# A change to a kernel

A Trainium2 kernel in raw Bass. Each change is traced through the code before it is run; then its result is given, and at the end why.

## The inputs

The reference program's inputs, by name, type and shape:

~~~text
x: float32 [32, 128, 128]
ctx_1024: float32 [32, 128, 128]
mask_1_bf0: bool [1]
mask_BxS2_fk0: float32 [32, 128]
L0_xattn_Wq: float32 [128, 128]
L0_xattn_Wk: float32 [128, 128]
L0_xattn_Wv: float32 [128, 128]
L0_xattn_Wo: float32 [128, 128]
L0_ffn_g1: float32 [128]
L0_ffn_be1: float32 [128]
L0_ffn_mix_w: float32 [128, 128]
L0_ffn_mix_b: float32 [128]
L0_ffn_g2: float32 [128]
L0_ffn_be2: float32 [128]
L0_ffn_router_w: float32 [128, 8]
L0_ffn_w1: float32 [8, 128, 512]
L0_ffn_b1: float32 [8, 512]
L0_ffn_w2: float32 [8, 512, 128]
L0_ffn_b2: float32 [8, 128]
L1_xattn_Wq: float32 [128, 128]
L1_xattn_Wk: float32 [128, 128]
L1_xattn_Wv: float32 [128, 128]
L1_xattn_Wo: float32 [128, 128]
L1_ffn_w1: float32 [512, 128]
L1_ffn_b1: float32 [512]
L1_ffn_w2: float32 [128, 512]
L1_ffn_b2: float32 [128]
L2_xattn_Wq: float32 [128, 128]
L2_xattn_bq: float32 [128]
L2_xattn_Wk: float32 [8, 128]
L2_xattn_bk: float32 [8]
L2_xattn_Wv: float32 [8, 128]
L2_xattn_bv: float32 [8]
L2_xattn_Wo: float32 [128, 128]
L2_xattn_bo: float32 [128]
L2_ffn_m1: float32 [128, 64]
L2_ffn_m2: float32 [64, 8, 64]
L2_ffn_mb: float32 [8, 64]
L2_ffn_w1: float32 [128, 8, 64]
L2_ffn_w2: float32 [64, 8, 128]
L2_ffn_b2: float32 [128]
L3_xattn_w_input: float32 [1, 128]
L3_xattn_dot_scale: float32 [128]
L3_ffn_Wg: float32 [8, 128]
L3_ffn_W1: float32 [8, 128, 512]
L3_ffn_W2: float32 [8, 256, 128]
~~~

## The kernel

This version passes the check below. Parts that the changes do not touch are left out, as marked.

~~~python
import concourse.bass as bass
from concourse import mybir
from contextlib import ExitStack
F32 = mybir.dt.float32
F32R = mybir.dt.float32r
BF16 = mybir.dt.bfloat16
F16 = mybir.dt.float16
FP8 = mybir.dt.float8e4
U32 = mybir.dt.uint32
ALU = mybir.AluOpType
ACT = mybir.ActivationFunctionType
AX = mybir.AxisListType
NB = 32
S = 128
D = 128
TOK = NB * S
GB = 4
GT = GB * S
HALF = GT // 2
NG = NB // GB
NH = 16
# ... lines 22 to 27 stand in the diff
CAPACITY = TOK * 2 * 5 // 4 // 8
class Steps:
    def __init__(self, eng, sem):
        self.eng, self.sem, self.base, self.n = eng, sem, 0, 0
    def start(self, base):
        self.base, self.n = base, 0
    def did(self, ins):
        ins.then_inc(self.sem, 1)
        self.n += 1
    def wait(self):
        self.eng.wait_ge(self.sem, self.base + self.n)
    def link(self, ins):
        self.did(ins)
        self.wait()
class Core:
    pass
def end_stage(nc, sems):
    nc.clear_and_free_semaphores(sems)
    nc.all_engine_barrier()
def multi_head_attention(nc, core, name, wq, wk, wv, wo, rope=False, shared_kv=None,
                         load_rest=None, experts=None):
    kd = DH if shared_kv else D
    kheads = 1 if shared_kv else NH
# ... lines 51 to 54 left out
        K1, X, Q1, V = range(4)
        K2 = Q2 = None
        PLACE = {V: 0, K1: 1, X: 3, Q1: 4}
    U = V + 1
    STATISTICS, NORMALISE = 0, 2
    def uses_at(place, g):
        return [(use, g + (1 if use == V else 2)) for use, at in PLACE.items() if at == place]
    QL, KL = (Q2, K2) if rope else (Q1, K1)
    dve_steps = 2 * (GB * 4 + GB + (2 if rope else 0) + (GB if shared_kv else 0))
    CREDIT = 2
    ctx = ExitStack()
    with ctx:
        def sb(what, shape, dt):
            return ctx.enter_context(nc.sbuf_tensor(f"{name}_{what}", shape, dt))
        def pb(what, dt=F32):
            return ctx.enter_context(nc.psum_tensor(f"{name}_{what}", [128, 2048 // mybir.dt.size(dt)], dt))
        sems = []
# ... lines 72 to 79 stand in the diff
        k_f = sb("k_f", [kd, GT], F32)
        q_f = sb("q_f", [D, GT], F32)
        raw = [sb(f"raw{i}", [D, 1, 512], F32) for i in range(2)] if experts else None
        rot_f = sb("rot_f", [D, GT], F32) if rope else None
        k_parts = sb("k_parts", [kd, 3, GT], BF16)
        q_parts = sb("q_parts", [D, 3, GT], BF16)
        split_r = sb("split_r", [D, GT], F32)
        stats = sb("stats", [S, GB, 6], F32)
        mv = sb("mv", [S, GB, 2], F32)
        rstd = sb("rstd", [S, GB], F32)
        xn = sb("xn", [S, GB, D], F32)
        xnT = sb("xnT", [D, GT], F32)
        neg_max = sb("neg_max", [S, NH], F32)
        max_r = sb("max_r", [S, NH], F32)
        max_parts = sb("max_parts", [S, 96], BF16)
        max_partsT = [sb(f"max_partsT{i}", [96, S], BF16) for i in range(2)]
        outT = sb("outT", [128, HQ, S], F32)
        rsum = sb("rsum", [S, NH], F32)
        out_n = sb("out_n", [S, D], F32)
        out_nT = sb("out_nT", [D, S], F32)
        s_bank = [pb(f"s_bank{i}") for i in range(2)]
        st_bank = [pb(f"st_bank{i}") for i in range(2)]
        pv_bank = pb("pv_bank")
        t_bank = pb("t_bank")
        wo_bank = pb("wo_bank")
        wo_bank16 = wo_bank[:, :].bitcast(BF16)
        prep_bank = pb("prep_bank")
        s_ready = sem("s_ready")
        max_done = sem("max_done")
# ... lines 109 to 114 stand in the diff
        ot_copied = sem("ot_copied")
        t4_ready = sem("t4_ready")
        o_norm = sem("o_norm")
        t1_ready = sem("t1_ready")
        ot1_copied = sem("ot1_copied")
        wo_ready = sem("wo_ready")
        x_added = sem("x_added")
        prep_ready = sem("prep_ready")
        prep_free = sem("prep_free")
        stats_done = sem("stats_done")
        rstd_done = sem("rstd_done")
        xn_done = sem("xn_done")
        k_lead = sem("k_lead")
        q_lead = sem("q_lead")
        k_split = sem("k_split")
        q_split = sem("q_split")
        kw_done = sem("kw_done")
        qw_done = sem("qw_done")
        ctx_loaded = [sem(f"ctx_loaded{i}") for i in range(2)]
        stack_loaded = [sem(f"stack_loaded{i}") for i in range(4)]
        raw_loaded = [sem(f"raw_loaded{i}") for i in range(2)]
        raw_split = sem("raw_split")
        dve_own = sem("dve_own")
        pool_own = sem("pool_own")
        fill_done = sem("fill_done")
        STACKED = 16 * 2
        def loop_of(eng):
            return eng.Fori(0, NG // 2)
        block = ctx.enter_context(nc.Block())
        @block.sync
        def _(sp):
            def load_ctx(g, p, at):
                if not (isinstance(g, int) and g < 2):
                    sp.wait_ge(prep_ready, U * (g - 1))
                sp.dma_start(ctxT[p][:, :], core.ctxT_dram[:, bass.ds(at * GT, GT)]).then_inc(ctx_loaded[p], 16)
            def store(g, p, parts, dram, split, written, again):
                sp.wait_ge(split, g + 1)
                for half in range(2):
                    to = dram[p][half].rearrange("i r t -> r i t")
                    now = parts[:, :, half * HALF:(half + 1) * HALF]
                    sp.dma_start(to[:, 0:3, :], now).then_inc(written, 16)
                    if again:
                        sp.dma_start(to[:, 3:5, :], now[:, 0:2, :]).then_inc(written, 16)
            def stack_half(g, p, half):
                slot = 2 * p + half
                if not (isinstance(g, int) and g < 2):
                    sp.wait_ge(pv_done, CREDIT + GB * g - 6 + 2 * half)
                for dest, dram, heads, step, written in ((k_stack[slot], core.k_scratch[kd], kheads, 0, kw_done),
                                                         (q_stack[slot], core.q_scratch, NH, 1, qw_done)):
                    core.settle(sp)
                    sp.wait_ge(written, 32 * (1 + step) * (g + 1))
                    rows = dram[p][half].rearrange("i (d h) t -> (i d) (h t)", h=heads)
# ... lines 167 to 173 stand in the diff
                        sp.wait_ge(raw_split, e - 1)
                    sp.dma_start(raw[p][:, :, :], experts[0][:, bass.ds(e, 1), :]).then_inc(raw_loaded[p], 16)
            def prep(g, p, nxt):
                load_ctx(g + 1, 1 - p, nxt)
                store(g, p, k_parts, core.k_scratch[kd], k_split, kw_done, False)
                store(g, p, q_parts, core.q_scratch, q_split, qw_done, True)
                for half in range(1 if isinstance(g, int) and g == NG else 2):
                    stack_half(g, p, half)
            load_ctx(0, 0, 0)
            prep(0, 0, 1)
            prep(1, 1, 2)
            if load_rest:
                load_rest(sp)
            fetch(0, 0)
            fetch(1, 1)
            with sp.Fori(0, NG // 2 - 1) as it:
                for gg in range(2):
# ... lines 191 to 206 left out
        def values(eng, g, p):
            eng.wait_ge(prep_ready, U * g + V + 1)
            if isinstance(g, int) and g == 0:
                eng.wait_ge(fill_done, 2)
            else:
                eng.wait_ge(pv_done, CREDIT + GB * (g - 1))
            core.settle(eng)
            src = prep_bank[:, :].rearrange("k (b h d) -> k b h d", b=GB, h=NH)[:, :, 0:kheads, :]
            dst = v_pad[p][:, :, :, 0:DH]
            if shared_kv:
                ins = eng.tensor_tensor(dst[:, :, 0, :], src[:, :, 0, :],
                                        shared_kv[2][:, None, :].to_broadcast([S, GB, DH]), ALU.add)
            else:
                ins = eng.copy(dst, src)
            ins.then_inc(prep_free, 1)
        def may_overwrite(eng, g, split, written, copies):
            if not (isinstance(g, int) and g == 0):
                eng.wait_ge(split, g)
                eng.wait_ge(written, 32 * copies * g)
                core.settle(eng)
# ... lines 227 to 232 stand in the diff
            for t in v_pad:
                pool.memset(t[:, :, :, DH:DH + 1], 1.0).then_inc(fill_done, 1)
            def inverse_deviation(g):
                pool.wait_ge(stats_done, g + 1)
                core.settle(pool)
                own.link(pool.tensor_scalar(rstd[:, :], mv[:, :, 1], LN_EPS, None, ALU.add))
                pool.tensor_tensor(rstd[:, :], rstd[:, :], core.minus_half[:, 0:GB], ALU.pow)\
                    .then_inc(rstd_done, 1)
            inverse_deviation(0)
            inverse_deviation(1)
            pool.wait_ge(q_split, 1)
            core.settle(pool)
            split_rest(pool, own, k_f, k_parts, kd, 1, KL, k_lead, k_split)
            split_rest(pool, own, q_f, q_parts, D, 1, QL, q_lead, q_split)
            first = own.n
            steps = 1 + 2 * 2 + (experts is not None)
# ... lines 249 to 255 left out
                        e = it * 2 + gg
                        lead, rest = (t[:, bass.ds(e, 1), :] for t in experts[1:])
                        pool.wait_ge(raw_loaded[gg], 16 * (it + 1))
                        core.settle(pool)
                        own.link(pool.tensor_copy(lead, raw[gg][:, :, :]))
                        core.settle(pool)
                        pool.tensor_tensor(rest, raw[gg][:, :, :], lead.bitcast(F32), ALU.subtract)\
                            .then_inc(raw_split, 1)
                    assert own.n == steps
        @block.scalar
        def _(act):
            scale = float(DH) ** -0.5
            def take_x(g):
                act.wait_ge(prep_ready, U * g + X + 1)
                if not (isinstance(g, int) and g == 0):
                    act.wait_ge(prep_ready, U * (g - 1) + QL + 1)
# ... lines 272 to 278 stand in the diff
                    act.wait_ge(pv_done, b + CREDIT - 1)
                act.activation(probsT[n % 2][:, c * HQ:(c + 1) * HQ, :], st_bank[c % 2][:, :].rearrange(
                    "k (a q) -> k a q", a=HQ), ACT.Exp, scale=scale).then_inc(exp_done, 1)
            def copy_out(b):
                act.wait_ge(t1_ready, START + b + 1)
                act.wait_ge(wo_ready, START + b)
                act.copy(out_nT[:, :], t_bank[:, 0:S]).then_inc(ot1_copied, 1)
            def copy_outT(b):
                act.wait_ge(pv_done, b + CREDIT)
                act.wait_ge(t4_ready, START + b)
                act.copy(outT[:, :, :].rearrange("p a q -> p (a q)"), pv_bank[:, :]).then_inc(ot_copied, 1)
            def take_projection(g, use, dst, parts, rows, bias, split, written, copies, lead):
                act.wait_ge(prep_ready, U * g + use + 1)
                core.settle(act)
                may_overwrite(act, g, split, written, copies)
                for to, done in ((dst[:, :], lead), (parts[:, 0, :], prep_free)):
                    if shared_kv:
                        ins = act.activation(to, prep_bank[0:rows, :], ACT.Identity, bias=bias)
                    else:
                        ins = act.copy(to, prep_bank[0:rows, :])
# ... lines 299 to 303 left out
                    values(act, g, p)
                elif not rope and use == K1:
                    take_projection(g, K1, k_f, k_parts, kd, shared_kv and shared_kv[1], k_split, kw_done, 1, k_lead)
                elif not rope and use == Q1:
                    take_projection(g, Q1, q_f, q_parts, D, shared_kv and shared_kv[0], q_split, qw_done, 2, q_lead)
            act.sem_inc(exp_done, CREDIT)
            act.sem_inc(ot1_copied, START)
            for g in range(2):
                for use in range(U - g):
                    take(use, g, g)
            copy_max(0, 0)
            with loop_of(act) as it:
                for n in range(2 * GB):
                    b = it * (2 * GB) + n
                    def place(j):
                        for use, g in uses_at(2 * (n % GB) + j, it * 2 + n // GB):
# ... lines 320 to 329 stand in the diff
            copy_outT(NB)
            copy_out(NB)
        @block.vector
        def _(dve):
            own = Steps(dve, dve_own)
            own.did(dve.memset(max_parts[:, :], 0.0))
            dve.sem_inc(x_added, START)
            dve.memset(pv_bank[:, :], 1.0).then_inc(pv_done, CREDIT)
            own.wait()
            def statistics(at):
                for j in range(GB):
                    own.did(dve.bn_stats(stats[:, j, :], core.x_tile(at * GB + j)))
                own.wait()
                core.settle(dve)
                for j in range(GB):
                    last = dve.bn_aggr(mv[:, j, :], stats[:, j, :])
                last.then_inc(stats_done, 1)
            def normalise(g, at):
                dve.wait_ge(rstd_done, g + 1)
                dve.wait_ge(stats_done, g + 1)
                if not (isinstance(g, int) and g == 0):
# ... lines 351 to 355 left out
            def rotate(g, use, dst, parts, split, written, copies, lead):
                first = use in (K1, Q1)
                table, into = (core.rope_cos, dst) if first else (core.rope_sin, rot_f)
# ... lines 359 to 364 left out
                if not first:
                    dve.wait_ge(prep_free, U * g + use + 1)
                    own.link(dve.tensor_tensor(dst[:, :], dst[:, :], rot_f[:, :], ALU.add))
                    dve.tensor_copy(parts[:, 0, :], dst[:, :]).then_inc(lead, 1)
                    dve.wait_ge(lead, g + 1)
            def prep(use, g, p):
                if use == V and shared_kv:
                    values(dve, g, p)
                elif rope and use in (K1, K2):
                    rotate(g, use, k_f, k_parts, k_split, kw_done, 1, k_lead)
                elif rope and use in (Q1, Q2):
                    rotate(g, use, q_f, q_parts, q_split, qw_done, 2, q_lead)
            def row_max(b, c):
                dve.wait_ge(s_ready, 4 * b + c + 1)
                dve.tensor_reduce(neg_max[:, c * HQ:(c + 1) * HQ], s_bank[c % 2][:, :].rearrange(
                    "q (a k) -> q a k", a=HQ), AX.X, ALU.max, negate=True).then_inc(max_done, 1)
            def split_max(b):
                dve.wait_ge(max_done, 4 * (b + 1))
                if not (isinstance(b, int) and b == 0):
                    dve.wait_ge(mt_ready, b)
                own.link(dve.tensor_copy(max_parts[:, 0:NH], neg_max[:, :]))
                own.link(dve.tensor_tensor(max_r[:, :], neg_max[:, :], max_parts[:, 0:NH], ALU.subtract))
                own.link(dve.tensor_copy(max_parts[:, 32:32 + NH], max_r[:, :]))
                dve.tensor_tensor(max_parts[:, 64:64 + NH], max_r[:, :], max_parts[:, 32:32 + NH],
                                  ALU.subtract).then_inc(m_split, 1)
                dve.wait_ge(m_split, b + 1)
            def divide(b):
                dve.wait_ge(t4_ready, START + b + 1)
                dve.wait_ge(t1_ready, START + b)
                out = t_bank[:, :].rearrange("q (c a v) -> q c a v", a=HQ, c=4)
                sums = rsum[:, :].rearrange("q (c a) -> q c a", c=4)
                own.link(dve.reciprocal(sums, out[:, :, :, DH]))
                dve.tensor_tensor(out_n[:, :].rearrange("q (c a d) -> q c a d", c=4, a=HQ), out[:, :, :, 0:DH],
                                  sums[:, :, :, None].to_broadcast([S, 4, HQ, DH]), ALU.mult).then_inc(o_norm, 1)
            def add_bias(b):
                if shared_kv:
                    own.did(dve.tensor_tensor(core.x_tile(b - 1), core.x_tile(b - 1), shared_kv[3], ALU.add))
            def add_x(b):
                if shared_kv:
                    own.wait()
                dve.wait_ge(wo_ready, START + b + 1)
                dve.tensor_tensor(core.x_tile(b - 1), core.x_tile(b - 1), wo_bank[:, 0:D], ALU.add)\
                    .then_inc(x_added, 1)
# ... lines 408 to 441 left out
                    add_x(b)
                    split_max(b + 2)
                    place(1)
            assert own.n == dve_steps, own.n
            own.start(head + dve_steps * (NG // 2))
            divide(NB)
            add_bias(NB)
            add_x(NB)
        @block.tensor
        def _(pe):
            def scores(b, n, c):
                slot, at = n // 2 % 4, (n % 2) * S
                if c == 0 and n % 2 == 0:
                    rounds = 1 + n // (2 * GB) + (0 if isinstance(b, int) else scores.it)
                    pe.wait_ge(stack_loaded[slot], STACKED * rounds)
                if not (isinstance(b, int) and b == 0 and c < 2):
# ... lines 458 to 477 stand in the diff
                if c == 0:
                    pe.wait_ge(ot_copied, b + 1)
                p = n // GB % 2
                for a in range(HQ):
                    h = c * HQ + a
                    last = pe.matmul(pv_bank[a * VW:(a + 1) * VW, c * S:(c + 1) * S],
                                     v_pad[p][:, n % GB, h % kheads, :], probsT[n % 2][:, h, :], start=True, stop=True)
                if c == 3:
                    last.then_inc(pv_done, 1)
            def transpose_max(b):
                pe.wait_ge(m_split, b + 1)
                if not (isinstance(b, int) and b == 0):
                    pe.wait_ge(x_added, START + b - 1)
                pe.transpose(wo_bank16[0:96, 0:S], max_parts[:, :], core.ident16[:, :]).then_inc(mt_ready, 1)
            def transpose_outT(b):
                pe.wait_ge(ot_copied, b + 1)
# ... lines 494 to 500 left out
            def project_out(b):
                pe.wait_ge(ot1_copied, START + b + 1)
                if isinstance(b, int) and b == NB:
                    pe.wait_ge(x_added, START + b)
                else:
                    pe.wait_ge(mt_copied, b + 2)
                pe.matmul(wo_bank[:, 0:D], out_nT[:, :], wo, start=True, stop=True).then_inc(wo_ready, 1)
            def prep(g, p, rounds, use):
                if not (isinstance(g, int) and U * g + use == 0):
# ... lines 510 to 527 left out
            for started in (t4_ready, t1_ready, wo_ready):
                pe.sem_inc(started, START)
            for g in range(2):
                for use in range(U - g):
                    prep(g, g, 1, use)
            for c in range(4):
                scores(0, 0, c)
            for c in range(4):
                scores(1, 1, c)
            transpose_max(0)
            with loop_of(pe) as it:
                for n in range(2 * GB):
                    b = it * (2 * GB) + n
                    scores.it = it
                    def place(j):
                        for use, g in uses_at(2 * (n % GB) + j, it * 2 + n // GB):
                            ahead = n // GB + (1 if use == V else 2)
# ... lines 545 to 556 stand in the diff
                    transpose_out(b)
                    scoresT(b, n, 3)
                    scores(b + 2, n + 2, 3)
                    place(1)
                    project_out(b)
                    probs_v(b, n, 2)
                    probs_v(b, n, 3)
            transpose_outT(NB)
            transpose_out(NB)
            project_out(NB)
    end_stage(nc, sems)
class Norm:
    def __init__(self, core, sb, sem, own, per_group=1):
        self.core, self.own, self.per = core, own, per_group
        self.stats = sb("stats", [S, GB, 6], F32)
        self.mv = sb("mv", [S, GB, 2], F32)
        self.rstd = sb("rstd", [S, GB], F32)
# ... lines 574 to 596 left out
def names(nc, ctx, name):
    def sb(what, shape, dt=F32):
        return ctx.enter_context(nc.sbuf_tensor(f"{name}_{what}", shape, dt))
    def pb(what, dt=F32):
        return ctx.enter_context(nc.psum_tensor(f"{name}_{what}", [128, 2048 // mybir.dt.size(dt)], dt))
    def sem(what):
        sem.all.append(nc.alloc_semaphore(name=f"{name}_{what}"))
        return sem.all[-1]
    sem.all = []
    return sb, pb, sem
def first(g):
    return isinstance(g, int) and g == 0
def quantised_ffn(nc, core, name, w1T, b1, wq, bq):
    FC = 4
    ctx = ExitStack()
    with ctx:
        sb, pb, sem = names(nc, ctx, name)
# ... lines 614 to 630 left out
        block = ctx.enter_context(nc.Block())
# ... lines 632 to 662 left out
        def _(act):
            def copy_xT(g, p):
                act.wait_ge(t_ready, g + 1)
                if not (isinstance(g, int) and g < 2):
                    act.wait_ge(h_ready, START + FC * (g - 1))
                act.copy(xnT[p][:, :], t_bank[:, :]).then_inc(t_copied, 1)
# ... lines 669 to 714 left out
def chosen_unit_ffn(nc, core, name, m1, m2b, w1, w2, b2, to_clear):
# ... lines 716 to 718 left out
    RUN = 8
    ctx = ExitStack()
    with ctx:
        sb, pb, sem = names(nc, ctx, name)
# ... lines 723 to 730 left out
        zeros = sb("zeros", [128, RUN * D])
# ... lines 732 to 754 left out
        ones_done = sem("ones_done")
# ... lines 756 to 758 left out
        block = ctx.enter_context(nc.Block())
        blocks = lambda t: t[:, :].rearrange("t (b w) -> t b w", b=BL)
        @block.sync
        def _(sp):
            sp.wait_ge(zeroed, 1)
            pieces = to_clear.rearrange("(n p r) d -> n p (r d)", p=128, r=RUN)
            for n in range(pieces.shape[0]):
                sp.dma_start(pieces[n], zeros[:, :]).then_inc(cleared, 16)
            sp.wait_ge(cleared, 16 * pieces.shape[0])
        @block.gpsimd
        def _(pool):
            own = Steps(pool, pool_own)
            pool.memset(zeros[:, :], 0.0).then_inc(zeroed, 1)
            pool.wait_ge(zeroed, 1)
            for n, t in enumerate(lrT):
                pool.memset(t[LR:LR + 1, :], 1.0).then_inc(ones_done, 1)
                pool.wait_ge(ones_done, n + 1)
# ... lines 776 to 784 left out
        def _(dve):
# ... lines 786 to 830 left out
            add_x(NB)
        @block.scalar
        def _(act):
            def copy_xT(g, p):
                act.wait_ge(t_ready, g + 1)
                if not (isinstance(g, int) and g < 2):
                    act.wait_ge(m_ready, GB * (g - 1))
                act.copy(xnT[p][:, :], t_bank[:, :]).then_inc(t_copied, 1)
            def copy_lr(g, p):
                act.wait_ge(lr_ready, g + 1)
                if not (isinstance(g, int) and g < 2):
                    act.wait_ge(l_ready, GB * (g - 1))
                act.copy(lrT[p][0:LR, :], t_bank[0:LR, :]).then_inc(lr_copied, 1)
            def copy_tops(b):
# ... lines 845 to 847 left out
                act.copy(topsT[:, :], o_bank16[:, 0:FC * S]).then_inc(oT_copied, 1)
# ... lines 849 to 867 left out
        def _(pe):
# ... lines 869 to 878 left out
            def logits(b, n, g):
# ... lines 880 to 882 left out
                if not (isinstance(b, int) and b < 2):
# ... lines 884 to 913 left out
            pe.wait_ge(ones_done, 2)
# ... lines 915 to 936 left out
def one_head_attention(nc, core, name, w_in, dot_scale):
    ctx = ExitStack()
    with ctx:
        sb, pb, sem = names(nc, ctx, name)
# ... lines 941 to 970 left out
        block = ctx.enter_context(nc.Block())
# ... lines 972 to 999 left out
        def _(dve):
# ... lines 1001 to 1009 left out
            def masked(g, p, rounds):
                dve.wait_ge(loaded[p], 32 * rounds)
                dve.wait_ge(a_ready, g + 1)
                if not (isinstance(g, int) and g < 2):
# ... lines 1014 to 1040 left out
        def _(act):
            def copy_xT(g):
# ... lines 1043 to 1045 left out
                act.copy(xnT[:, :], t_bank[:, :]).then_inc(t_copied, 1)
                act.wait_ge(t_copied, g + 1)
                act.activation(xsT[:, :], xnT[:, :], ACT.Copy, scale=dot_scale).then_inc(xs_done, 1)
            def exps(g, p):
                act.wait_ge(max_done, g + 1)
                if not (isinstance(g, int) and g < 2):
# ... lines 1052 to 1061 left out
            with act.Fori(0, NG // 2) as it:
                for p in range(2):
# ... lines 1064 to 1066 left out
                    act.copy(probsT[:, :], p_bank[:, :]).then_inc(p_copied, 1)
# ... lines 1068 to 1070 left out
        def _(pe):
# ... lines 1072 to 1078 left out
            def logits(g, p, rounds):
# ... lines 1080 to 1083 left out
                for j in range(GB):
                    dst = a_bank[:, j * S:(j + 1) * S]
                    pe.matmul(dst, xnT[:, j * S:(j + 1) * S], w_in, start=True, stop=False)
                    last = pe.matmul(dst, xsT[:, j * S:(j + 1) * S], ctxT[p][:, j * S:(j + 1) * S],
# ... lines 1088 to 1114 left out
def expert_ffn(nc, core, name, w1_lead, w1_rest, w2_dram, b1, router_w, dense=None, capacity=None):
# ... lines 1116 to 1120 left out
    with ctx:
        sb, pb, sem = names(nc, ctx, name)
# ... lines 1123 to 1138 left out
        pick = sb("pick", [S, 2, GB, NE])
# ... lines 1140 to 1147 left out
            before = sb("before", [S, GB + 1, NE])
# ... lines 1149 to 1176 left out
        own = Steps(None, dve_own)
# ... lines 1178 to 1180 left out
        block = ctx.enter_context(nc.Block())
# ... lines 1182 to 1211 left out
        def _(dve):
# ... lines 1213 to 1248 left out
            def top_two(src):
# ... lines 1250 to 1260 left out
                for k in range(2):
                    own.did(dve.tensor_tensor(pick[:, k, :, :], core.iota8[:, None, :].to_broadcast([S, GB, NE]),
# ... lines 1263 to 1274 left out
            def step_gates(g, at, p):
                dve.wait_ge(e_done, g + 1)
                if dense:
# ... lines 1278 to 1281 left out
                    own.link(dve.tensor_tensor(pick[:, 0, :, :], pick[:, 0, :, :], pick[:, 1, :, :], ALU.add))
                    if not (isinstance(g, int) and g < 2):
                        dve.wait_ge(y_added, CREDIT + NE * (g - 1))
                    dve.tensor_tensor(gates[p][:, :, :], pr[:, :, :], pick[:, 0, :, :], ALU.mult).then_inc(g_done, 1)
                else:
# ... lines 1287 to 1291 left out
                    own.link(dve.tensor_tensor(lg[:, :, :], pick[:, 0, :, :], pick[:, 1, :, :], ALU.add))
                    dve.tensor_copy(chosen16[:, :, :], lg[:, :, :]).then_inc(c_done, 1)
                    for k in range(2):
                        own.did(dve.tensor_tensor(pick[:, k, :, :], pick[:, k, :, :], over_e(gate2[:, k, :]), ALU.mult))
                    own.wait()
                    own.link(dve.tensor_tensor(pr[:, :, :], pick[:, 0, :, :], pick[:, 1, :, :], ALU.add))
            def step_capacity(g, at, p):
# ... lines 1299 to 1308 left out
                if not (isinstance(g, int) and g < 2):
# ... lines 1310 to 1332 left out
            def gate_values(i, e):
                if not (isinstance(i, int) and i < 2):
# ... lines 1335 to 1361 left out
        def _(act):
            def step_n(g, p):
                act.wait_ge(n_ready, g + 1)
                act.copy(nT[:, :], t_bank[:, :]).then_inc(n_copied, 1)
            def step_r(g, p):
                act.wait_ge(r_ready, g + 1)
                if not (isinstance(g, int) and g < 2):
                    act.wait_ge(h_ready, START + NE * HC * (g - 1))
                    act.wait_ge(r_split, g)
                act.copy(rT[p][:, :], t_bank[:, :])
                act.copy(r_lead[p][:, :], t_bank[:, :]).then_inc(r_copied, 1)
# ... lines 1373 to 1378 left out
            def step_gT(g, p):
                act.wait_ge(gT_ready, g + 1)
                act.copy(gatesT[:, :], t_bank[0:NE, :]).then_inc(gT_copied, 1)
            steps = {"n": step_n, "r": step_r, "exp": step_exp, "gT": step_gT}
            def activate(i, e):
                for f in range(FC):
                    act.wait_ge(h_ready, START + HC * i + f + 1)
                    if dense:
                        if f == 0 and not (isinstance(i, int) and i < 2):
# ... lines 1388 to 1407 left out
        def _(pe):
# ... lines 1409 to 1417 left out
            def step_mix(g, p):
# ... lines 1419 to 1421 left out
                for j in range(GB):
                    dst = r_bank[:, j * D:(j + 1) * D]
                    pe.matmul(dst, nT[:, j * S:(j + 1) * S], dense[4], start=True, stop=False)
                    last = pe.matmul(dst, core.ones_row[0:1, 0:S], dense[5], start=False, stop=True)
# ... lines 1426 to 1499 left out
def capacity_ffn(nc, core, name, w1_lead, w1_rest, w2_dram, router_w, capacity, slots_in, slots_out, out):
    NE, FC = 8, w2_dram.shape[2]
    RT = 8
    NR = NB // RT
    UT = 256
# ... lines 1505 to 1511 left out
    with ctx:
        sb, pb, sem = names(nc, ctx, name)
        w2 = sb("w2", [128, NE, FC, D])
        stats = sb("stats", [S, NB, 6])
        mv = sb("mv", [S, NB, 2])
        rstd = sb("rstd", [S, NB])
        xn = sb("xn", [S, NB, D])
# ... lines 1519 to 1523 left out
        pick = [sb(f"pick{i}", [S, 2, RT, NE]) for i in range(2)]
# ... lines 1525 to 1528 left out
        slot = sb("slot", [S, 2, RT])
# ... lines 1530 to 1532 left out
        index = sb("index", [S, 2, 2, NB], U32)
        diff = [sb(f"diff{i}", [S, RT]) for i in range(2)]
        share = sb("share", [S, 2, RT])
        gates = sb("gates", [S, 2, NB])
# ... lines 1537 to 1576 left out
        block = ctx.enter_context(nc.Block())
# ... lines 1578 to 1580 left out
        def _(sp):
# ... lines 1582 to 1589 left out
            sp.wait_ge(scattered, 16 * 2 * NB)
# ... lines 1591 to 1602 left out
        def _(pool):
# ... lines 1604 to 1621 left out
            for b in range(NB):
# ... lines 1623 to 1630 left out
        def _(dve):
# ... lines 1632 to 1649 left out
            def choose(c):
                picked = pick[c % 2]
                dve.wait_ge(l_ready, 2 * (c + 1))
                logits = l_bank[c % 2][:, 0:RT * NE].rearrange("t (b e) -> t b e", b=RT)
                for k, left in enumerate((logits, rest_l[:, :, :])):
# ... lines 1655 to 1667 left out
            def locate(c):
# ... lines 1669 to 1676 left out
                own.link(dve.tensor_tensor(placed[:, :, :, :], pick[c % 2][:, :, :, :],
                                           place[:, None, :, :].to_broadcast([S, 2, RT, NE]), ALU.mult))
                own.link(dve.tensor_reduce(slot[:, :, :], placed[:, :, :, :], AX.X, ALU.add))
                own.link(dve.tensor_tensor(over[:, :, :], slot[:, :, :], limit[c % 2][:, :, :], ALU.is_ge))
                own.did(dve.scalar_tensor_tensor(where[:, 0, :, :], over[:, :, :], SKIP, slot[:, :, :],
                                                 ALU.mult, ALU.add))
                own.did(dve.scalar_tensor_tensor(where[:, 1, :, :], limit[c % 2][:, :, :], -1.0, slot[:, :, :],
# ... lines 1684 to 1730 left out
            for b in range(NB):
# ... lines 1732 to 1740 left out
        def _(act):
            def copy_xn(g):
# ... lines 1743 to 1745 left out
                act.copy(xnT[g % 2][:, :], t_bank[g % 2][:, :]).then_inc(t_copied, 1)
# ... lines 1747 to 1758 left out
            def lead(u):
# ... lines 1760 to 1762 left out
                act.copy(x_lead[u % 2][:, :], t_bank[u % 2][:, 0:UT]).then_inc(lead_done, 1)
# ... lines 1764 to 1769 left out
            def copy_y(u):
# ... lines 1771 to 1773 left out
                act.copy(ye[u % BUF][:, :, :].rearrange("p j d -> p (j d)"), y_bank[u % 2][:, 0:2 * D])\
# ... lines 1775 to 1785 left out
        def _(pe):
# ... lines 1787 to 1793 left out
            def logits(g):
                c, half = g // 2, g % 2
# ... lines 1796 to 1798 left out
                for j in range(GB):
                    at = (half * GB + j) * NE
# ... lines 1801 to 1830 left out
            def hidden(u):
                e, p = u // UPE, u % 2
                pe.wait_ge(rest_done, u + 1)
                for bank, c0, free, ready in ((h_bank[p], 0, a_done, i_ready), (v_bank[p], FC, h_done, v_ready)):
                    if u >= 2:
                        pe.wait_ge(free, u - 1)
                    for f in range(FC):
                        dst = bank[:, f * UT:(f + 1) * UT]
                        w_lead = w1_lead[:, e, (c0 + f) * 128:(c0 + f + 1) * 128]
                        w_rest = w1_rest[:, e, (c0 + f) * 128:(c0 + f + 1) * 128]
                        pe.matmul(dst, w_lead, x_lead[p][:, :], start=True, stop=False)
                        pe.matmul(dst, w_lead, x_rest[p][:, :], start=False, stop=False)
                        last = pe.matmul(dst, w_rest, x_lead[p][:, :], start=False, stop=True)
# ... lines 1844 to 1865 left out
def program(nc, ap, out, stages=range(8)):
    core = Core()
    ctx = ExitStack()
    with ctx:
        def sb(what, shape, dt=F32):
            return ctx.enter_context(nc.sbuf_tensor(what, shape, dt))
        def dram(what, shape, dt):
            return nc.dram_tensor(what, shape, dt, kind="Internal").ap()
        x_sb = sb("x_sb", [S, (1 + NB + GB) * D])
        x_all = x_sb[:, D:(1 + NB) * D].rearrange("t (b d) -> t b d", d=D)
        core.x_tile = lambda b: x_sb[:, bass.ds((b + 1) * D, D)]
        core.wrapped = lambda g: g % NG
        core.x_group = lambda g: x_sb[:, bass.ds(g * GT + D, GT)]
        core.moe_steps = lambda dense: 37 if dense else 31
        settled = ctx.enter_context(nc.semaphore("settled"))
        core.settle = lambda eng: eng.sem_inc(settled, 1)
        core.ctxT_dram, core.ctx_dram, core.mask_dram = ap["ctxT"], ap["ctx"], ap["mask"]
        core.q_scratch = [dram(f"q_scratch{i}", (2, 5, D, HALF), BF16) for i in range(2)]
        core.k_scratch = {n: [dram(f"k_scratch{n}_{i}", (2, 3, n, HALF), BF16) for i in range(2)] for n in (D, DH)}
# ... lines 1885 to 1891 stand in the diff
        core.ones_row = sb("ones_row", [1, S])
        core.iota8 = sb("iota8", [S, 8])
        core.earlier = sb("earlier", [S, S], BF16)
        wide_earlier = sb("wide_earlier", [S, S])
        core.ones16 = sb("ones16", [S, S], BF16)
        core.first_tie = sb("first_tie", [128, 128], BF16)
        wide_first_tie = sb("wide_first_tie", [128, 128])
        loads = [(wide_earlier[:, :], ap["earlier"], "earlier"),
                 (core.iota8[:, :], ap["iota8"].to_broadcast([S, 8]), "iota8"),
                 (wide_first_tie[:, :], ap["first_tie"], "first_tie"),
                 (core.ident[:, :], ap["ident"], "ident"), (core.rope_cos[:, :], ap["rope_cos"], "rope_cos"),
                 (core.rope_sin[:, :], ap["rope_sin"], "rope_sin")]
        def weight(what, shape):
            t = sb(f"w_{what}", shape)
            loads.append((t[tuple([slice(None)] * len(shape))], ap[what], f"w_{what}"))
            return t[tuple([slice(None)] * len(shape))]
        def spread(what, n, dt=F32):
            t = sb(f"w_{what}", [128, n], dt)
            loads.append((t[:, :], ap[what].to_broadcast([128, n]), f"w_{what}"))
# ... lines 1911 to 1925 left out
        q_w1, q_b1 = weight("L1_w1", [D, 512]), weight("L1_b1", [128, 4])
        q_w2f, q_b2f = weight("L1_w2", [128, 4, D]), spread("L1_b2", D)
        q_w2 = sb("q_w2", [128, 4, D], FP8)[:, :, :]
        q_b2h = sb("q_b2h", [128, D], F16)[:, :]
        q_b2 = sb("q_b2", [128, D])[:, :]
        c_m1, c_m2b = weight("L2_m1", [D, 64]), weight("L2_m2b", [65, 512])
        c_w1, c_w2, c_b2 = weight("L2_w1", [D, 512]), weight("L2_w2", [128, 4, D]), spread("L2_b2", D)
        a3_w, a3_s = weight("L3_w_in", [D, 128]), weight("L3_dot_scale", [D, 1])
        exp_w1_lead, exp_w1_rest = sb("exp_w1_lead", [D, 8, 512], F32R), sb("exp_w1_rest", [D, 8, 512], F32R)
        x_loaded = ctx.enter_context(nc.semaphore("x_loaded"))
        first_loaded = ctx.enter_context(nc.semaphore("first_loaded"))
        rest_loaded = ctx.enter_context(nc.semaphore("rest_loaded"))
        quantised = ctx.enter_context(nc.semaphore("quantised"))
        needed_first = ("ident", "w_L0_wq", "w_L0_wk", "w_L0_wv", "w_L0_wo")
        first_loads = [load for load in loads if load[2] in needed_first]
        rest_loads = [load for load in loads if load[2] not in needed_first]
# ... lines 1942 to 1949 stand in the diff
                    sp.dma_start(dst, src).then_inc(first_loaded, 16)
                sp.dma_start(x_all, ap["x"].rearrange("b t d -> t b d")).then_inc(x_loaded, 16)
                if 0 not in stages:
                    load_rest(sp)
                sp.wait_ge(x_loaded, 16)
            @block.gpsimd
            def _(pool):
                pool.memset(x_sb[:, 0:D], 0.0)
                pool.memset(x_sb[:, (1 + NB) * D:], 0.0)
                pool.memset(core.minus_half[:, :], -0.5)
                pool.memset(core.ones_row[:, :], 1.0)
            @block.vector
            def _(dve):
# ... lines 1963 to 1969 stand in the diff
                def _(dve):
                    dve.wait_ge(rest_loaded, 16 * len(rest_loads))
                    dve.tensor_copy(core.earlier[:, :], wide_earlier[:, :])
                    dve.tensor_copy(core.first_tie[:, :], wide_first_tie[:, :])
                    dve.tensor_copy(q_w2, q_w2f, saturate=False)
                    dve.tensor_copy(q_b2h, q_b2f).then_inc(quantised, 1)
                    dve.wait_ge(quantised, 1)
                    dve.tensor_copy(q_b2, q_b2h)
        if 0 not in stages:
            convert_rest()
        if 0 in stages:
            multi_head_attention(nc, core, "A0", [att["L0", "q"]], [att["L0", "k"]], att["L0", "v"], att["L0", "o"],
                                 load_rest=load_rest, experts=(ap["L0_exp_w1"], exp_w1_lead, exp_w1_rest))
            convert_rest()
        if 1 in stages:
            expert_ffn(nc, core, "E0", exp_w1_lead, exp_w1_rest, ap["L0_exp_w2"], moe0_b1, moe0_router, dense=moe0)
        if 2 in stages:
            multi_head_attention(nc, core, "A1", [att["L1", "q"], att["L1", "q_rot"]],
                                 [att["L1", "k"], att["L1", "k_rot"]], att["L1", "v"], att["L1", "o"], rope=True)
        if 3 in stages:
            quantised_ffn(nc, core, "F1", q_w1, q_b1, q_w2, q_b2)
        if 4 in stages:
            multi_head_attention(nc, core, "A2", [att["L2", "q"]], [att["L2", "k"]], att["L2", "v"], att["L2", "o"],
                                 shared_kv=(bq, bk, bv, bo), experts=(ap["L3_exp_w1"], exp_w1_lead, exp_w1_rest))
        if 5 in stages:
            chosen_unit_ffn(nc, core, "F2", c_m1, c_m2b, c_w1, c_w2, c_b2, slots_in)
        if 6 in stages:
            one_head_attention(nc, core, "A3", a3_w, a3_s)
        if 7 in stages:
            capacity_ffn(nc, core, "E3", exp_w1_lead, exp_w1_rest, ap["L3_exp_w2"], moe3_router, CAPACITY,
                         slots_in, slots_out, out)
# ... lines 2001 to 2011 stand in the diff
    c["first_tie"] = (np.eye(128, dtype=np.float32) - np.triu(same, 1)).astype(np.float32)
    half = 4
    inv_freq = (1.0 / np.float32(10000.0) ** (np.arange(0, 8, 2, dtype=np.float32) / np.float32(8))).astype(np.float32)
    angle = np.outer(np.arange(128, dtype=np.float32), inv_freq).astype(np.float32)
    cos, sin = np.cos(angle), np.sin(angle)
    d = np.arange(128) // 16
    c["rope_cos"] = np.ascontiguousarray(cos[:, d % half].T).astype(np.float32)
    c["rope_sin"] = np.ascontiguousarray((sin[:, d % half] * np.where(d < half, -1.0, 1.0)).T).astype(np.float32)
    return c
def laid_out(i):
    import numpy as np
    a = {}
    by_column = lambda w: np.ascontiguousarray(w.reshape(-1, 16, 8).transpose(0, 2, 1).reshape(-1, 128))
    turn = lambda w: np.ascontiguousarray(np.transpose(np.asarray(w)))
    a["x"] = np.ascontiguousarray(i["x"])
    a["ctx"] = np.ascontiguousarray(i["ctx_1024"])
# ... lines 2028 to 2078 left out
~~~

## The check

Each version is built for the chip and then run in the instruction-level simulator with its race detector on. The run must end, and the outputs must be finite and agree with the reference within bounds. A version can fail by a data race, a semaphore race, a deadlock, NaN or inf, wrong values, a read of memory that it has not written, or a refusal by the build. The simulator fills memory that was never written with NaN and refuses most reads of bytes that still belong to an earlier tile.

## Change 1, to the kernel above

~~~diff
--- before.py
+++ after.py
@@ -22,6 +22,7 @@
 DH = D // NH
 HQ = NH // 4
 COMBO = 9 * DH
+WITH_MAX = COMBO + 3
 VW = 32
 LN_EPS = 1e-5
 START = 1
@@ -72,8 +73,8 @@
         def sem(what):
             sems.append(nc.alloc_semaphore(name=f"{name}_{what}"))
             return sems[-1]
-        q_stack = [sb(f"q_stack{i}", [COMBO, NH, HALF], BF16) for i in range(4)]
-        k_stack = [sb(f"k_stack{i}", [COMBO, kheads, HALF], BF16) for i in range(4)]
+        q_stack = [sb(f"q_stack{i}", [WITH_MAX, NH, HALF], BF16) for i in range(4)]
+        k_stack = [sb(f"k_stack{i}", [WITH_MAX, kheads, HALF], BF16) for i in range(4)]
         ctxT = [sb(f"ctxT{i}", [D, GT], F32) for i in range(2)]
         v_pad = [sb(f"v_pad{i}", [S, GB, kheads, VW], F32) for i in range(2)]
         probsT = [sb(f"probsT{i}", [S, NH, S], F32) for i in range(2)]
@@ -109,6 +110,8 @@
         m_split = sem("m_split")
         mt_ready = sem("mt_ready")
         mt_copied = sem("mt_copied")
+        max_loaded = [sem(f"max_loaded{i}") for i in range(2)]
+        ones_done = sem("ones_done")
         st_ready = sem("st_ready")
         exp_done = sem("exp_done")
         pv_done = sem("pv_done")
@@ -167,7 +170,10 @@
                     span = rows.shape[1]
                     three = bass.AP(tensor=rows.tensor, offset=rows.offset,
                                     ap=[[span, 3 * DH], [step * DH * span, 3], [1, span]])
-                    sp.dma_start(dest[:, :, :].rearrange("r h t -> r (h t)"), three).then_inc(stack_loaded[slot], 16)
+                    if isinstance(g, int) and g == 0 and half == 0 and step == 0:
+                        sp.wait_ge(ones_done, 4)
+                    sp.dma_start(dest[0:COMBO, :, :].rearrange("r h t -> r (h t)"), three)\
+                        .then_inc(stack_loaded[slot], 16)
             def fetch(e, p):
                 if experts:
                     if not isinstance(e, int):
@@ -227,6 +233,9 @@
         @block.gpsimd
         def _(pool):
             own = Steps(pool, pool_own)
+            for n, t in enumerate(k_stack):
+                pool.memset(t[64:WITH_MAX, :, :], 1.0).then_inc(ones_done, 1)
+                pool.wait_ge(ones_done, n + 1)
             for t in v_pad:
                 own.did(pool.memset(t[:, :, :, :], 0.0))
             own.wait()
@@ -272,7 +281,12 @@
                 act.copy(xnT[:, :], prep_bank[:, :]).then_inc(prep_free, 1)
             def copy_max(b, q):
                 act.wait_ge(mt_ready, b + 1)
-                act.copy(max_partsT[q][:, :], wo_bank16[0:96, 0:S]).then_inc(mt_copied, 1)
+                act.copy(max_partsT[q % 2][:, :], wo_bank16[0:96, 0:S]).then_inc(mt_copied, 1)
+                act.wait_ge(mt_copied, b + 1)
+                at = (q % 2) * S
+                for part in range(3):
+                    act.dma_start(q_stack[q // 2 % 4][COMBO + part:COMBO + part + 1, :, at:at + S],
+                                  max_partsT[q % 2][32 * part:32 * part + NH, :]).then_inc(max_loaded[q % 2], 16)
             def exps(b, n, c):
                 act.wait_ge(st_ready, 4 * b + c + 1)
                 if c == 0:
@@ -320,10 +334,10 @@
                             take(use, g, (n // GB + (1 if use == V else 2)) % 2)
                     copy_outT(b)
                     exps(b, n, 0)
+                    copy_max(b + 1, n + 1)
                     exps(b, n, 1)
                     place(0)
                     exps(b, n, 2)
-                    copy_max(b + 1, (n + 1) % 2)
                     copy_out(b)
                     exps(b, n, 3)
                     place(1)
@@ -458,20 +472,18 @@
                     pe.wait_ge(max_done, 4 * b + c - 1)
                 for a in range(HQ):
                     h = c * HQ + a
-                    last = pe.matmul(s_bank[c % 2][:, a * S:(a + 1) * S], q_stack[slot][:, h, at:at + S],
-                                     k_stack[slot][:, h % kheads, at:at + S], start=True, stop=True)
+                    last = pe.matmul(s_bank[c % 2][:, a * S:(a + 1) * S], q_stack[slot][0:COMBO, h, at:at + S],
+                                     k_stack[slot][0:COMBO, h % kheads, at:at + S], start=True, stop=True)
                 last.then_inc(s_ready, 1)
             def scoresT(b, n, c):
                 pe.wait_ge(exp_done, 4 * b + c - 1 + CREDIT)
                 if c == 0:
-                    pe.wait_ge(mt_copied, b + 1)
+                    pe.wait_ge(max_loaded[n % 2], 48 * (4 * scores.it + n // 2 + 1))
                 slot, at = n // 2 % 4, (n % 2) * S
                 for a in range(HQ):
                     h = c * HQ + a
-                    dst = st_bank[c % 2][:, a * S:(a + 1) * S]
-                    pe.matmul(dst, k_stack[slot][:, h % kheads, at:at + S], q_stack[slot][:, h, at:at + S],
-                              start=True, stop=False)
-                    last = pe.matmul(dst, core.pick_head[:, h, :], max_partsT[n % 2][:, :], start=False, stop=True)
+                    last = pe.matmul(st_bank[c % 2][:, a * S:(a + 1) * S], k_stack[slot][:, h % kheads, at:at + S],
+                                     q_stack[slot][:, h, at:at + S], start=True, stop=True)
                 last.then_inc(st_ready, 1)
             def probs_v(b, n, c):
                 pe.wait_ge(exp_done, 4 * b + c + 1 + CREDIT)
@@ -545,12 +557,12 @@
                             prep(g, ahead % 2, it + 1 + ahead // 2, use)
                     scoresT(b, n, 0)
                     scores(b + 2, n + 2, 0)
+                    transpose_max(b + 1)
                     scoresT(b, n, 1)
                     transpose_outT(b)
                     scores(b + 2, n + 2, 1)
                     place(0)
                     scoresT(b, n, 2)
-                    transpose_max(b + 1)
                     scores(b + 2, n + 2, 2)
                     probs_v(b, n, 0)
                     probs_v(b, n, 1)
@@ -1885,7 +1897,6 @@
         slots_in, slots_out = (dram(what, (8 * CAPACITY, D), F32) for what in ("slots_in", "slots_out"))
         core.ident = sb("ident", [128, 128])
         core.ident16 = sb("ident16", [128, 128], BF16)
-        core.pick_head = sb("pick_head", [96, NH, S], BF16)
         core.rope_cos = sb("rope_cos", [D, S])
         core.rope_sin = sb("rope_sin", [D, S])
         core.minus_half = sb("minus_half", [128, 2 * GB])
@@ -1942,8 +1953,7 @@
         def load_rest(sp):
             for dst, src, _ in rest_loads:
                 sp.dma_start(dst, src).then_inc(rest_loaded, 16)
-        with nc.sbuf_tensor("wide_pick", [96, NH, S], F32) as wide_pick, nc.Block() as block:
-            first_loads.append((wide_pick[:, :, :], ap["pick_head"], "wide_pick"))
+        with nc.Block() as block:
             @block.sync
             def _(sp):
                 for dst, src, _ in first_loads:
@@ -1963,7 +1973,6 @@
                 dve.memset(core.ones16[:, :], 1.0)
                 dve.wait_ge(first_loaded, 16 * len(first_loads))
                 dve.tensor_copy(core.ident16[:, :], core.ident[:, :])
-                dve.tensor_copy(core.pick_head[:, :, :], wide_pick[:, :, :])
         def convert_rest():
             with nc.Block() as block:
                 @block.vector
@@ -2001,11 +2010,6 @@
 def shape_constants():
     import numpy as np
     c = {"ident": np.eye(128, dtype=np.float32)}
-    pick = np.zeros((96, 16, 128), np.float32)
-    for part in range(3):
-        for h in range(16):
-            pick[32 * part + h, h, :] = 1.0
-    c["pick_head"] = pick
     c["iota8"] = np.arange(8, dtype=np.float32).reshape(1, 8)
     c["earlier"] = np.triu(np.ones((128, 128), np.float32), 1)
     same = np.kron(np.eye(2, dtype=np.float32), np.ones((64, 64), np.float32))
~~~

### Trace

1. Hunks in order.
 - `WITH_MAX = COMBO + 3`: DH = 8, COMBO = 72, so 75.
 - `q_stack`, `k_stack`: 75 partitions instead of 72, same bytes per partition.
 - New semaphores `max_loaded[0..1]` and `ones_done`.
 - `stack_half`: wait for `ones_done` 4 before the first k load; destination `dest[0:COMBO]`.
 - Pool: memset rows 64..74 of the four `k_stack` to 1.0.
 - `copy_max`: after the copy, three ACT DMAs into rows 72..74 of `q_stack`, on `max_loaded[q % 2]`.
 - ACT loop: `copy_max(b + 1, n + 1)` moves before `exps(b, n, 1)`.
 - PE: `scores` reads rows 0..71; `scoresT` reads all 75, waits on `max_loaded`, and has one matmul per head.
 - PE loop: `transpose_max(b + 1)` moves before `scoresT(b, n, 1)`.
 - `pick_head`, `wide_pick` and the constant go.

2. Arithmetic. The old second matmul added to every k row the sum of rows 32*part+h of `max_partsT`. Now the k rows 72..74 are 1.0 and the q rows 72+part, head h, hold row 32*part+h. The product sum is the same three terms. `start=True, stop=True` is right for a single matmul in each 128-column range. Same value; closed.

3. Shapes. The DMA destination is [1, 16, 128] and the source [16, 128]: 2048 bf16 elements each, in the same order. Is a rank mismatch accepted? The neighbouring load pairs a [72, heads*256] destination with a [24, 3, span] pattern, so the builder takes equal counts with different shapes. Partition 72 is reached through dim 0 on the SBUF side. The memset starts at partition 64 with 11 rows. The matmul contracts over 75 partitions from 0, with bf16 on both sides.

4. Who writes k rows 72..74 before the first read? `pool.memset(t[64:WITH_MAX, :, :], 1.0).then_inc(ones_done, 1)`, four times with waits 1..4. SP waits for `ones_done` 4 at g = 0, half 0, step 0, the first stack load issued. All later stack loads follow it on SP, so rows 64..71 get their k data after the ones. PE waits for `stack_loaded[slot]`, posted by those loads, so it inherits the order. SP never writes rows 72..74. Closed.

5. First trips of `max_loaded`. The prologue's `copy_max(0, 0)`: waits mt_ready 1, copies, waits mt_copied 1, then posts 3 x 16 = 48 to `max_loaded[0]`. PE's `scoresT(0, 0, 0)` waits 48*(0+0+1) = 48. Block 1: `copy_max(1, 1)` posts 48 to `max_loaded[1]`; `scoresT(1, 1, 0)` waits 48. For it = 1, n = 0, block 8: the wait is 48*5 = 240, and even blocks 0, 2, 4, 6, 8 give five rounds. Block 7's trip calls `copy_max(8, 8)`: parity 0 and slot 8//2%4 = 0, which matches block 8's n = 0. Block 31 waits 48*(12+3+1) = 768 on `max_loaded[1]`, sixteen odd blocks. Counts agree.

6. Can block b+2's increments meet block b's wait? Block 2's DMA needs mt_ready 3, from `transpose_max(2)` in trip 1. PE passed `scoresT(0, 0, 0)` and its full wait long before. Full multiples only, so the three DMAs sharing a semaphore are harmless.

7. Reuse of `max_partsT`. `copy_max(b + 1)` overwrites the buffer whose DMAs for b-1 read it. It waits for mt_ready b+2; that transpose follows `scoresT(b-1, ...)`, which waited for the DMAs' full count. Within one trip, `act.wait_ge(mt_copied, b + 1)` orders copy before DMA. Reuse of q rows 72..74: slot 0 for block 8 was last read by `scoresT(0)` and its DMA is behind mt_ready 9; PE matmuls complete in program order, by the Trainium skill's TensorE page. `scores` reads only rows 0..71 meanwhile. Closed.

8. Does moving `transpose_max(b + 1)` deadlock or spoil `wo_bank`? It needs m_split b+2 and x_added START+b. Both come from DVE trip b-1: `add_x(b-1)` then `split_max(b+1)`. `add_x(b-1)` needs `project_out(b-1)`, in PE trip b-1. ACT's `copy_max(b+1)` needs the transpose, which sits behind `scoresT(b, n, 0)` and `scores(b+2, ..., 0)`; the former needs exp 4b-1 and the DMAs of trip b-1. No edge returns to ACT after its `copy_max`. `scoresT(b, n, 2)` needs `exps(b, n, 0)`, which stays ahead of `copy_max`. On `wo_bank`, `project_out(b)` still waits for mt_copied b+2. No cycle on the printed lines; the DVE prologue is left out, but `split_max(b + 2)` in the loop implies blocks 0 and 1 there.

9. Last trip: it = 3, n = 7, b = 31. ACT runs `copy_max(32, 8)`, so three DMAs read `max_partsT[0]`, write rows 72..74 of `q_stack[0]` and raise `max_loaded[0]` from 16*48 = 768 to 816. Who waits for 816? The largest PE wait on `max_loaded[0]` is block 30's: 48*(12+3+1) = 768. After the loop ACT has only `copy_outT(NB)` and `copy_out(NB)`; PE has `transpose_outT(NB)`, `transpose_out(NB)`, `project_out(NB)`, the last waiting for ot1_copied and x_added. The omitted SP, Pool and DVE lines are unchanged and cannot name a semaphore that did not exist. So nobody waits for 816.

10. Does something else order that completion? Before the change, block 32's work ended in an ACT copy posting mt_copied, and `project_out(31)` waited for it. mt_copied now shows only that the copy finished before the DMAs were issued. `end_stage` then runs `nc.clear_and_free_semaphores(sems)` on a list including `max_loaded`, followed by `all_engine_barrier()`. The DMA page of the Trainium skill gives the completion semaphore as the ordering available for a DMA; ACT reaching a barrier does not show that its DMA landed. Elsewhere the kernel closes such tails explicitly: `sp.wait_ge(cleared, ...)`. So the increments 769..816 are unordered with the clear.

11. The same missing wait has a second effect: once the `with ctx` closes, `q_stack[0]` and `max_partsT[0]` are free for stage 1 while the DMAs may still write and read them. That is a possible data race, met after the clear.

12. Removal of `pick_head`: its load, conversion and use all go; `first_loads` keeps a consistent count through `len(first_loads)`. Nothing printed still names it.

13. Weighing. Steps 2 to 8 and 12 close. The open fault is the surplus block 32: its three DMAs are never awaited, on any schedule. The clear at the end of the first attention stage comes before reuse of the SBUF, so the semaphore race is expected first, with the data race in the next stage as the second candidate. A pass would need the block's end or the clear to wait for outstanding DMAs, which no printed line shows.

Verdict before the run: it fails with a semaphore race (chance of passing: 10 in 100).

### Result

The version failed with a semaphore race.

~~~text
SemaphoreRace: Pool (I-2528) clears semaphore 110:A0_max_loaded0 from 816 to 0 but is not ordered after these increments of it, which may then land after it:
  Activation (I-877) (incremented it to 784)
  Activation (I-878) (incremented it to 800)
  Activation (I-879) (incremented it to 816)
~~~

## Trying a fix

Steps 9 and 10 found it. `A0_max_loaded0` goes to 784, 800 and 816 by Activation I-877 to I-879, the three DMAs of block 32, and Pool I-2528 clears it unordered. A wait for 48 * (NB // 2 + 1) = 816 on the issuing engine must precede the stage's end.

~~~diff
--- before.py
+++ after.py
@@ -344,4 +344,5 @@
             copy_outT(NB)
             copy_out(NB)
+            act.wait_ge(max_loaded[0], 48 * (NB // 2 + 1))
         @block.vector
         def _(dve):
~~~

Even blocks 0 to 32 give 17 rounds of 48, exactly 816, so ACT cannot leave its program before all three last DMAs land. That also covers their accesses to `max_partsT[0]` and `q_stack[0]`. Odd blocks end at 768, which PE already awaits. No deadlock follows: the DMAs depend on nothing after the wait. The remaining risk is a fault in the rope or shared_kv stages that the first stage's failure hid; the printed counts are the same there. Chance of passing: 88 in 100.

The patched version passed the check.

The pass confirms that the final wait on ACT orders 784, 800 and 816 before the clear, and that the later stages hid no second fault under this check; the patched version was not run on a chip. The patch cures the fault and adds no wait inside the loop. The same wait at the end of SP's program would also serve.

## Why change 1 failed

The message gives the rule: a clear must be ordered after every earlier increment of the semaphore. The Trainium skill's DMA page agrees that completion is known only from the full semaphore count. Before the change the surplus block ended in a copy, whose `mt_copied` `project_out(31)` awaited.

On a chip the ordering is equally absent, and a late increment would leave a freed semaphore non-zero. However, much work separates issue from clear, so whether it would strike is unclear and not run.

The trace in hindsight. The forecast before the run was right. Steps 9 and 10 decided it and hold: one found the surplus increments that no wait covers, the other tied them to the clear. Step 8 inferred the left-out DVE prologue, and step 9 argued about left-out lines from the new name. The patched version keeps the early `transpose_max`, the ones rows and the stack layout, and its pass supports the closures of steps 4 and 8. Step 11's possible race on `q_stack[0]` and `max_partsT[0]` is not shown by any run as failing; the final wait removes it in the patched version.

To carry over. When a semaphore is cleared after a loop that issues DMAs on it, compare the total increments, any surplus last trip included, with the largest wait that is ordered before the clear. Increments above that wait must be ordered before the clear in some other way.
